# A change to a kernel

A Trainium2 kernel in Tile for eight cores. Each change is traced through the code before it is run; then its result is given, and at the end why.

## The inputs

From the reference program:

~~~python
kernel_name = 'mk_adj_resnorm_d1_adj_r2_11efc2'
_drawn_inputs = setup_float32
def setup_float32(seed: int=0):
    np.random.seed(seed)
    _w = jnp.asarray
    def _rec_inputs():
        import jax
        import jax.numpy as jnp
        _gk = jax.random.key(0)
        x = -0.0005207 + 1.001 * jax.random.normal(jax.random.fold_in(_gk, 1), (4096, 256), jnp.float32)
        _w = (1.0 + jnp.arange(4096, dtype=jnp.float32)) ** (-0.5)
        _w = _w / _w.mean()
        _pij = jnp.clip(0.00195312 * _w[:, None] * _w[None, :], 0.0, 1.0)
        _a = jax.random.uniform(jax.random.fold_in(_gk, 2), (4096, 4096)) < _pij
        _af = _a.astype(jnp.float32)
        adj = _af
        return (x, adj)
    x, adj = _rec_inputs()
    def _L0_gnn_setup():
        import jax, jax.numpy as jnp
        import numpy as np
        N = 2048
        INPUT_DIM = 256
        KEY_DIM = 64
        OUT_DIM = 256
        N_HEADS = 8
        def _xavier_normal(key, shape, gain):
            fan_in, fan_out = (shape[-2], shape[-1])
            std = gain * (2.0 / (fan_in + fan_out)) ** 0.5
            return jax.random.normal(key, shape, dtype=jnp.float32) * std
        key = jax.random.key(0)
        kx, ka, kk, kq, kv, ko = jax.random.split(key, 6)
        gain = 2.0 ** 0.5
        node_matrix = jax.random.normal(kx, (N, INPUT_DIM), dtype=jnp.float32)
        adjacency_matrix = jax.random.randint(ka, (N, N), 0, 2).astype(jnp.float32)
        Wks = _xavier_normal(kk, (N_HEADS, INPUT_DIM, KEY_DIM), gain)
        Wqs = _xavier_normal(kq, (N_HEADS, INPUT_DIM, KEY_DIM), gain)
        Wvs = _xavier_normal(kv, (N_HEADS, INPUT_DIM, KEY_DIM), gain)
        Wo = _xavier_normal(ko, (N_HEADS, KEY_DIM, OUT_DIM), gain)
        return {'node_matrix': node_matrix, 'adjacency_matrix': adjacency_matrix, 'Wks': Wks, 'Wqs': Wqs, 'Wvs': Wvs, 'Wo': Wo}
    _L0_gnn_all = _L0_gnn_setup()
    _L0_gnn_in = {k: v for k, v in _L0_gnn_all.items() if k in ('Wks', 'Wqs', 'Wvs', 'Wo')}
    del _L0_gnn_all
    return {'x': x, 'adj': adj, 'L0_gnn_Wks': _L0_gnn_in['Wks'], 'L0_gnn_Wqs': _L0_gnn_in['Wqs'], 'L0_gnn_Wvs': _L0_gnn_in['Wvs'], 'L0_gnn_Wo': _L0_gnn_in['Wo']}
def setup_float32(seed=0):
    import zlib
    import numpy as np
    out = dict(_drawn_inputs(seed))
    spreads = {}
    factors = {}
    for name, (base, spread) in spreads.items():
        noise = np.random.default_rng([zlib.crc32(name.encode()), seed]).standard_normal(out[name].shape)
        drawn = base * np.exp(spread * noise) if base else spread * noise
        out[name] = jnp.asarray(drawn.astype(out[name].dtype))
    for name, factor in factors.items():
        out[name] = (out[name] * factor).astype(out[name].dtype)
    return out
def setup_inputs():
    return {k: jnp.asarray(v).astype(jnp.bfloat16) for k, v in setup_float32(0).items()}
~~~

## The kernel

This version passes the check below.

~~~python
import ml_dtypes
import numpy as np
import concourse.bass as bass
from concourse import mybir
dt = mybir.dt
ALU = mybir.AluOpType
ACTF = mybir.ActivationFunctionType
AX = mybir.AxisListType
BF, F32, I32, U32 = dt.bfloat16, dt.float32, dt.int32, dt.uint32
BIG = 1.0e16
BLOCKS = ((0, 512, 48), (512, 1024, 40), (1536, 1024, 32), (2560, 1024, 24), (3584, 512, 16))
NCAND = sum(b[2] for b in BLOCKS)
TAKE = (11, 8, 6, 5, 2)
NREST = NCAND - 32
def input_shard_spec():
    return {}
def groups_of_rows():
    deg = np.minimum(256.0 / np.sqrt(1.0 + 8.0 * np.arange(512)), 256.0) + 1.0
    tot, cnt = np.zeros(32), np.zeros((32, 4), int)
    g, k = np.zeros(512, int), np.zeros(512, int)
    for n in range(512):
        free = [l for l in range(32) if cnt[l, n % 4] < 4]
        l = min(free, key=lambda i: (tot[i] + (16 - cnt[i].sum()) * 5.0, i))
        g[n], k[n] = l, cnt[l].sum()
        cnt[l, n % 4] += 1
        tot[l] += deg[n]
    return g, k
def constants():
    bf = ml_dtypes.bfloat16
    g, k = groups_of_rows()
    n = np.arange(512)
    ind = np.zeros((128, 4, 32), np.float32)
    ind[n % 128, n // 128, g] = 2.0 ** (k + 8)
    p = np.arange(128)
    sel = np.zeros((128, 4, 2, 8, 16), np.float32)
    for t in range(4):
        for lq in range(8):
            for kk in range(16):
                sel[p % 32 == 8 * t + lq, t, kk // 8, lq, kk] = 1
    msk = np.zeros((128, 4, 32), np.float32)
    msk[p, p // 32, :] = 1
    rep = np.zeros((128, 8, 8, 16), np.float32)
    for h in range(8):
        rep[p, p // 16, h, p % 16] = -BIG
    ident = np.eye(128, dtype=np.float32)
    bits = np.zeros((128, NCAND + 1), np.int32)
    o = 0
    for start, _, cap in BLOCKS:
        bits[:, o : o + cap] = 0x40000000 | start // 512
        o += cap
    bits[:, :NCAND] |= (p // 32 << 3)[:, None]
    bits[:, NCAND] = 1 << (p % 8)
    q = 16 * g + k
    rows = np.zeros((8, 128, 8), np.int32)
    for core in range(8):
        rows[core, q % 128, q // 128] = 8 * n + core
        rows[core, q % 128, 4 + q // 128] = n
    iota = np.zeros((128, 256), np.float32)
    iota[0] = np.arange(256)
    places = np.broadcast_to(2.0 ** (np.arange(16, dtype=np.float32) + 8), (128, 16))
    first = np.concatenate([ind.reshape(128, -1), ident, places, iota], 1).astype(bf)
    rest = np.concatenate([a.reshape(128, -1) for a in (sel, msk, rep)], 1).astype(bf)
    return first, rest, bits, rows
def kernel(tc, ins, outs):
    nc = tc.nc
    x, adj = ins["x"], ins["adj"]
    wk, wq, wv, wo = (ins["L0_gnn_" + n] for n in ("Wks", "Wqs", "Wvs", "Wo"))
    out = outs[0]
    pid = nc.partition_id()
    c_first, c_rest, c_bits, c_rows = constants()
    d_first = nc.inline_tensor(c_first, name="c_first")
    d_rest = nc.inline_tensor(c_rest, name="c_rest")
    d_bits = nc.inline_tensor(c_bits, name="c_bits")
    d_rows = nc.inline_tensor(c_rows, name="c_rows")
    adj_n = adj[:, :].rearrange("(u p r) m -> r p u m", u=4, r=8)
    out_n = out[:, :].rearrange("(n r) d -> n (r d)", r=8)
    with tc.sbuf_pool(name="per", bufs=1) as per:
        first = per.tile([128, 528], BF, name="first")
        rest = per.tile([128, c_rest.shape[1]], BF, name="rest")
        bits = per.tile([128, NCAND + 1], I32, name="bits")
        rows_i = per.tile([128, 8], I32, name="rows")
        ones = per.tile([128, 32], BF, name="ones")
        eps = per.tile([128, 1], F32, name="eps")
        A = [per.tile([128, 4, cols], BF, name=f"A{b}") for b, (_, cols, _) in enumerate(BLOCKS)]
        xq = per.tile([128, 4, 256], BF, name="xq")
        GT = per.tile([128, 2, 32, 128], BF, name="GT")
        YT = per.tile([128, 2, 8, 512], BF, name="YT")
        wq_s = per.tile([128, 2, 8, 64], BF, name="wq_s")
        wk_s = per.tile([128, 2, 8, 64], BF, name="wk_s")
        wv_s = per.tile([128, 2, 8, 64], BF, name="wv_s")
        wo_s = per.tile([128, 4, 256], BF, name="wo_s")
        nc.vector.memset(ones[:], 1.0)
        nc.vector.memset(eps[:], 1e-5)
        nc.scalar.dma_start(out=rows_i[:], in_=d_rows[bass.ds(pid, 1), :, :].rearrange("r p t -> (r p) t"))
        nc.scalar.dma_start(out=first[:], in_=d_first[:, :])
        nc.scalar.dma_start(out=bits[:], in_=d_bits[:, :])
        nc.scalar.preload_act_table_set("natural_log_exp_and_others")
        for b, (start, cols, _) in enumerate(BLOCKS):
            nc.sync.dma_start(out=A[b][:], in_=adj_n[bass.ds(pid, 1), :, :, start : start + cols])
        for w, ws in ((wq, wq_s), (wk, wk_s)):
            for c in range(2):
                nc.sync.dma_start(out=ws[:, c, :, :], in_=w[:, c * 128 : (c + 1) * 128, :].rearrange("h d k -> d h k"))
        nc.sync.dma_start(out=rest[:], in_=d_rest[:, :])
        for c in range(2):
            nc.sync.dma_start(out=wv_s[:, c, :, :], in_=wv[:, c * 128 : (c + 1) * 128, :].rearrange("h d k -> d h k"))
        nc.sync.dma_start(out=wo_s[:], in_=wo[:, :, :].rearrange("(a b) k o -> (b k) a o", b=2))
        ind = first[:, 0:128].rearrange("p (u l) -> p u l", u=4)
        ident = first[:, 128:256]
        iota = first[:, 272:528]
        sel = rest[:, 0:1024].rearrange("p (t h f) -> p t h f", t=4, h=2)
        msk = rest[:, 1024:1152].rearrange("p (s r) -> p s r", s=4)
        rep = rest[:, 1152:2176].rearrange("p (l f) -> p l f", l=8)
        bit = bits[:, NCAND : NCAND + 1]
        rows = rows_i[:].bitcast(U32)
        every = [per.tile([128, 8, 256], BF, name=f"every{t}") for t in range(4)]
        flags = per.tile([128, 8, 16], BF, name="flags")
        class Tail:
            def __init__(self, t, sb, pp):
                self.t, self.sb, self.pp = t, sb, pp
            def heads(self):
                t = self.t
                self.pz = self.pp.tile([128, 4, 128], F32, name="pz", tag="e")
                for a in range(4):
                    for b in range(2):
                        for c in range(2):
                            nc.tensor.matmul(self.pz[64 * b : 64 * b + 64, a, :], lhsT=wv_s[:, c, 2 * a + b, :], rhs=YT[:, c, 2 * a + b, 128 * t : 128 * t + 128], start=c == 0, stop=c == 1)
            def heads_out(self):
                self.ZT = self.sb.tile([128, 4, 128], BF, name="ZT", bufs=2)
                nc.scalar.copy(self.ZT[:], self.pz[:])
            def residual(self):
                self.po = self.pp.tile([128, 256], F32, name="po", tag="e")
                nc.tensor.matmul(self.po[:], lhsT=ident, rhs=xq[:, self.t, :], start=True, stop=False)
            def outputs(self):
                for a in range(4):
                    nc.tensor.matmul(self.po[:], lhsT=self.ZT[:, a, :], rhs=wo_s[:, a, :], start=False, stop=a == 3)
            def moments(self):
                st = self.sb.tile([128, 6], F32, name="bst", bufs=2)
                self.mv = self.sb.tile([128, 2], F32, name="mv", bufs=2)
                nc.vector.bn_stats(out=st[:], in_=self.po[:])
                nc.vector.bn_aggr(out=self.mv[:], in_=st[:])
            def root(self):
                self.rs = rs = self.sb.tile([128, 2], F32, name="rs", bufs=2)
                nc.scalar.activation(rs[:, 0:1], self.mv[:, 1:2], ACTF.Ln, bias=eps[:])
                nc.scalar.activation(rs[:, 1:2], rs[:, 0:1], ACTF.Exp, scale=-0.5)
            def norm(self):
                self.mine = self.sb.tile([128, 256], BF, name="mine", bufs=4)
                nc.vector.tensor_scalar(self.mine[:], self.po[:], self.mv[:, 0:1], self.rs[:, 1:2], ALU.subtract, ALU.mult)
        def send(t, mine, cc):
            cc.remote_dma_broadcast_einops(every[t][:], mine[:], remote_sem=cc.sems[t], repeat="R p f -> S p R f")
            cc.wait_inc(cc.sems[t], 16, acquire=[every[t][:]])
        stores = []
        def store(t):
            one = nc.gpsimd.indirect_dma_start(
                out=out_n, out_offset=bass.IndirectOffsetOnAxis(ap=rows[:, 4 + t : 5 + t], axis=0), in_=every[t][:].rearrange("p r d -> p (r d)"), in_offset=None
            )
            for other in stores:
                tc.declare_no_dep(one.ins, other, reason="the tiles hold different rows")
            stores.append(one.ins)
        group = [list(range(8))]
        with tc.sbuf_pool(name="fast", bufs=1) as fs, tc.psum_pool(name="fastp", bufs=2) as pp:
            with tc.collective(replica_groups=group, shared_outs=[flags[:]] + [e[:] for e in every], sems=5) as cc:
                full = attention(tc, x, pid, A, rows, xq, GT, YT, wq_s, wk_s, ind, ident, iota, ones, sel, msk, rep, bit, bits, flags, fs, pp, cc, Tail, send, store)
        with tc.If(full > 0):
            dense(tc, x, A, GT, YT, first, ident)
            with tc.sbuf_pool(name="again", bufs=1) as sb, tc.psum_pool(name="againp", bufs=2) as pp:
                with tc.collective(replica_groups=group, shared_outs=[e[:] for e in every], sems=4) as cc:
                    for t in range(4):
                        tl = Tail(t, sb, pp)
                        for stage in (tl.heads, tl.residual, tl.heads_out, tl.outputs, tl.moments, tl.root, tl.norm):
                            stage()
                        send(t, tl.mine, cc)
                stores.clear()
                for t in range(4):
                    store(t)
def attention(tc, x, pid, A, rows, xq, GT, YT, wq_s, wk_s, ind, ident, iota, ones, sel, msk, rep, bit, bits, flags, fs, pp, cc, Tail, send, store):
    nc = tc.nc
    ovf = fs.tile([128, 8], F32, name="ovf")
    idxM = fs.tile([128, 4, 32], U32, name="idxM")
    idxS = fs.tile([128, 16], U32, name="idxS")
    B4 = fs.tile([128, 4, 192], BF, name="B4")
    B0 = fs.tile([128, 512], BF, name="B0")
    cand = fs.tile([128, NCAND], F32, name="cand")
    ki = fs.tile([128, NCAND], I32, name="ki")
    km = fs.tile([128, 32], I32, name="km")
    kr = fs.tile([128, NREST], I32, name="kr")
    PSs = [fs.tile([128, 2, 128], BF, name=f"PS{i}") for i in range(4)]
    for t in PSs:
        nc.vector.memset(t[:], 0.0)
    for t in range(4):
        nc.gpsimd.indirect_dma_start(out=xq[:, t, :], out_offset=None, in_=x[:, :], in_offset=bass.IndirectOffsetOnAxis(ap=rows[:, t : t + 1], axis=0))
    for b, (start, cols, _) in enumerate(BLOCKS):
        for u in range(4):
            lo, hi = max(start, 1024 * u), min(start + cols, 1024 * u + 1024)
            if lo < hi:
                v = A[b][:, u, lo - start : hi - start].rearrange("p (n r) -> p n r", r=8)[:, :, bass.ds(pid, 1)]
                d = slice((lo - 1024 * u) // 8, (hi - 1024 * u) // 8)
                nc.vector.tensor_tensor(out=v, in0=v, in1=ident[:, d].unsqueeze(2), op=ALU.max)
    o = om = 0
    for b, (start, cols, cap) in enumerate(BLOCKS):
        n = cols // 4
        pw = pp.tile([128, 256], F32, name="pw", tag="a")
        av = A[b][:].rearrange("p u (a s e) -> p u s e a", s=4, e=8)
        io = iota.rearrange("p (e a) -> p e a", e=8)[:, :, 0 : n // 8]
        for s in range(4):
            nc.tensor.matmul(pw[32 * s : 32 * s + 32, 0:n], lhsT=ones, rhs=io, start=True, stop=False, tile_position=(0, 32 * s))
        for u in range(4):
            for s in range(4):
                keyed = nc.tensor.matmul(pw[32 * s : 32 * s + 32, 0:n], lhsT=ind[:, u, :], rhs=av[:, u, s, :, :], start=False, stop=u == 3, tile_position=(0, 32 * s))
        key = fs.tile([128, 256], F32, name="key", bufs=3)
        src = pw
        for r in range(cap // 8):
            m8 = cand[:, o + 8 * r : o + 8 * r + 8]
            nc.vector.max(out=m8, in_=src[:, 0:n])
            if r < cap // 8 - 1:
                nc.vector.match_replace(out=key[:, 0:n], in_to_replace=m8, in_values=src[:, 0:n], imm_value=-1.0)
                src = key
        (nc.scalar.copy if b < 3 else nc.vector.tensor_copy)(ki[:, o : o + cap], cand[:, o : o + cap])
        take = TAKE[b]
        for dst, at, lo, hi in ((km, om, 0, take), (kr, o - om, take, cap)):
            nc.vector.scalar_tensor_tensor(dst[:, at : at + hi - lo], ki[:, o + lo : o + hi], 5, bits[:, o + lo : o + hi], ALU.logical_shift_left, ALU.bitwise_or)
        o, om = o + cap, om + take
    nodes(nc, fs, km[:], 128, 32, "m", idxM[:, 0:1, :])
    srt = fs.tile([128, 96], I32, name="srt")
    sp = fs.tile([32, 64], I32, name="sp")
    krf, srtf, spf = kr[:].bitcast(F32), srt[:].bitcast(F32), sp[:].bitcast(F32)
    def merge(lo, hi):
        for r in range(lo, hi):
            nc.vector.max(out=srtf[:, 8 * r : 8 * r + 8], in_=krf)
            if r < 11:
                nc.vector.match_replace(out=krf, in_to_replace=srtf[:, 8 * r : 8 * r + 8], in_values=krf, imm_value=0.0)
    merge(0, 4)
    c3 = fs.tile([32, 4, 32], F32, name="c3")
    for s in range(4):
        nc.vector.tensor_copy(c3[:, s, :], srtf[32 * s : 32 * s + 32, 0:32])
    c3v = c3[:].rearrange("p s r -> p (s r)")
    for q in range(8):
        nc.vector.max(out=spf[:, 8 * q : 8 * q + 8], in_=c3v)
        if q < 8:
            nc.vector.match_replace(out=c3v, in_to_replace=spf[:, 8 * q : 8 * q + 8], in_values=c3v, imm_value=0.0)
    st = fs.tile([32, 2, 32], U32, name="st")
    nodes(nc, fs, sp[:], 32, 64, "s", st[:])
    stv = st[:].rearrange("p a (x y) -> p a x y", y=2)
    for par in range(2):
        for hi in range(2):
            d = 64 * par + 32 * hi
            spilled = nc.vector.tensor_copy(out=idxS[d : d + 32, :], in_=stv[:, hi, :, par])
    def gather(idx, name, bufs):
        t = fs.tile([128, 256], BF, name=name, bufs=bufs)
        nc.gpsimd.indirect_dma_start(out=t[:], out_offset=None, in_=x[:, :], in_offset=bass.IndirectOffsetOnAxis(ap=idx, axis=0))
        return t
    pairs = [4, 5, 6, 7, 1, 2, 3, 8, 9, 10, 11, 12, 13, 14, 15]
    members = {pr: [2 * pr, 2 * pr + 1] for pr in pairs}
    xm, xs = {}, {}
    def main_rows(prs):
        for pr in prs:
            for l in members[pr]:
                xm[l] = gather(idxM[:, 0, l : l + 1], "xm", 30)
    def spill_rows(prs):
        for pr in prs:
            xs[pr] = gather(idxS[:, pr : pr + 1], "xs", 15)
    class Pair:
        def __init__(self, pr):
            self.pr, self.gs = pr, members[pr]
        def rows(self):
            self.pt = pp.tile([128, 2, 3, 128], BF, name="ptx", tag="a")
            for c in range(2):
                for l in self.gs:
                    nc.tensor.transpose(self.pt[:, c, 2 * (l % 2), :], xm[l][:, c * 128 : c * 128 + 128], ident)
                nc.tensor.transpose(self.pt[:, c, 1, :], xs[self.pr][:, c * 128 : c * 128 + 128], ident)
        def rows_out(self):
            self.XT = fs.tile([128, 2, 3, 128], BF, name="XT", bufs=4)
            nc.scalar.copy(self.XT[:], self.pt[:])
        def scores(self):
            XTv = self.XT[:].rearrange("p c b r -> p c (b r)").rearrange("p c (g r) -> p c g r", g=2)
            self.ps = ps = pp.tile([128, 2, 192], F32, name="ps", tag="b")
            for l in self.gs:
                i = l % 2
                nc.tensor.matmul(ps[:, i, :], lhsT=GT[:, 0, l, :], rhs=XTv[:, 0, i, :], start=True, stop=False)
                m, q = (64, 0) if i else (0, 128)
                nc.tensor.matmul(ps[:, i, m : m + 128], lhsT=rep[:, l % 8, :], rhs=B4[:, l // 8, 0:128], start=False, stop=False, skip_group_check=True)
                nc.tensor.matmul(ps[:, i, q : q + 64], lhsT=rep[:, l % 8, :], rhs=B4[:, l // 8, 128:192], start=False, stop=False, skip_group_check=True)
                nc.tensor.matmul(ps[:, i, :], lhsT=GT[:, 1, l, :], rhs=XTv[:, 1, i, :], start=False, stop=True)
        def top(self):
            self.nm = fs.tile([128, 2], F32, name="nm", bufs=4)
            nc.vector.tensor_reduce(out=self.nm[:], in_=self.ps[:], axis=AX.X, op=ALU.max, negate=True)
        def exps(self):
            self.P = fs.tile([128, 2, 192], BF, name="P", bufs=4)
            self.sm = fs.tile([128, 2], F32, name="sm", bufs=4)
            for l in self.gs:
                i = l % 2
                nc.scalar.activation(self.P[:, i, :], self.ps[:, i, :], ACTF.Exp, bias=self.nm[:, i : i + 1], accum_out=self.sm[:, i : i + 1])
        def scale(self):
            P, sm = self.P, self.sm
            nc.vector.reciprocal(sm[:], sm[:])
            for l in self.gs:
                i = l % 2
                nc.vector.tensor_scalar(P[:, i, :], P[:, i, :], sm[:, i : i + 1], None, ALU.mult)
        def turn(self):
            self.pt = pp.tile([128, 3, 128], BF, name="ptp", tag="c", bufs=1)
            Pv = self.P[:].rearrange("p g r -> p (g r)")
            for i in range(3):
                nc.tensor.transpose(self.pt[:, i, :], Pv[:, 128 * i : 128 * i + 128], ident)
        def turn_out(self):
            self.PT = fs.tile([128, 2, 128], BF, name="PT", bufs=3)
            self.PS = PSs[self.pr % 4]
            nc.vector.tensor_copy(out=self.PT[:], in_=self.pt[:, 0:3:2, :])
            for l in self.gs:
                i = l % 2
                nc.vector.tensor_copy(out=self.PS[64 * i : 64 * i + 64, i, :], in_=self.pt[64 * i : 64 * i + 64, 1, :])
        def sums(self):
            self.py = pp.tile([128, 2, 2, 128], F32, name="py", tag="d", bufs=1)
            for l in self.gs:
                i = l % 2
                for c in range(2):
                    nc.tensor.matmul(self.py[:, i, c, :], lhsT=xm[l][:, c * 128 : c * 128 + 128], rhs=self.PT[:, i, :], start=True, stop=False)
                    nc.tensor.matmul(self.py[:, i, c, :], lhsT=xs[self.pr][:, c * 128 : c * 128 + 128], rhs=self.PS[:, i, :], start=False, stop=True)
        def sums_out(self):
            dst = YT[:, :, :, 32 * self.pr + 16 * 0:32 * self.pr + 32].rearrange("p c h (g k) -> p (c h) g k", k=16)
            src = self.py[:].rearrange("p g c (h k) -> p (c h) g k", k=16)
            (nc.vector.tensor_copy if self.pr % 2 else nc.scalar.copy)(dst, src)
    class Heavy:
        def __init__(self, l, n):
            self.l, self.n = l, n
            self.xg = [xm[l]] + [gather(idxM[:, i, l : l + 1], f"xg{l}{i}", 1) for i in range(1, n)]
        def rows(self):
            self.pt = pp.tile([128, 2, 4, 128], BF, name="ptx0", tag="a")
            for c in range(2):
                for i in range(self.n):
                    nc.tensor.transpose(self.pt[:, c, i, :], self.xg[i][:, c * 128 : c * 128 + 128], ident)
        def rows_out(self):
            self.XT = fs.tile([128, 2, 4, 128], BF, name="XT0", bufs=2)
            nc.scalar.copy(self.XT[:, :, 0 : self.n, :], self.pt[:, :, 0 : self.n, :])
        def scores(self):
            w = 128 * self.n
            self.pw = pp.tile([128, 512], F32, name="ps0", tag="b")
            self.ps = self.pw[:, 0:w]
            for c in range(2):
                nc.tensor.matmul(self.ps, lhsT=GT[:, c, self.l, :], rhs=self.XT[:, c, 0 : self.n, :], start=c == 0, stop=False)
            nc.tensor.matmul(self.ps, lhsT=rep[:, self.l, :], rhs=B0[:, 0:w], start=False, stop=True)
        def top(self):
            self.nm = fs.tile([128, 1], F32, name="nm0", bufs=2)
            nc.vector.tensor_reduce(out=self.nm[:], in_=self.ps, axis=AX.X, op=ALU.max, negate=True)
        def exps(self):
            self.sm = fs.tile([128, 1], F32, name="sm0", bufs=2)
            self.Pw = fs.tile([128, 512], BF, name="P0", bufs=2)
            self.P = self.Pw[:, 0 : 128 * self.n]
            nc.scalar.activation(self.P, self.ps, ACTF.Exp, bias=self.nm[:], accum_out=self.sm[:])
        def scale(self):
            nc.vector.reciprocal(self.sm[:], self.sm[:])
            nc.vector.tensor_scalar(self.P, self.P, self.sm[:], None, ALU.mult)
        def turn(self):
            self.pt = pp.tile([128, 4, 128], BF, name="ptp0", tag="c", bufs=1)
            for i in range(self.n):
                nc.tensor.transpose(self.pt[:, i, :], self.P[:, 128 * i : 128 * i + 128], ident)
        def turn_out(self):
            self.PT = fs.tile([128, 4, 128], BF, name="PT0", bufs=2)
            nc.vector.tensor_copy(out=self.PT[:, 0 : self.n, :], in_=self.pt[:, 0 : self.n, :])
        def sums(self):
            self.py = pp.tile([128, 2, 128], F32, name="py0", tag="d", bufs=1)
            for c in range(2):
                for i in range(self.n):
                    nc.tensor.matmul(self.py[:, c, :], lhsT=self.xg[i][:, c * 128 : c * 128 + 128], rhs=self.PT[:, i, :], start=i == 0, stop=i == self.n - 1)
        def sums_out(self):
            nc.scalar.copy(YT[:, :, :, 16 * self.l : 16 * self.l + 16].rearrange("p c h k -> p (c h) k"), self.py[:].rearrange("p c (h k) -> p (c h) k", k=16))
    with tc.issue_after(spilled.ins):
        pb = pp.tile([128, 4, 128], F32, name="pb", tag="c", bufs=1)
        spread(nc, fs, km[:], 128, 32, sel, msk, pb, "m")
        unset(nc, fs, pb[:], bit, B4[:, :, 0:128], [128, 4, 128], "m")
        pb = pp.tile([128, 4, 64], F32, name="pb2", tag="c", bufs=1)
        spread(nc, fs, sp[:], 32, 64, sel, None, pb, "s")
        unset(nc, fs, pb[:], bit, B4[:, :, 128:192], [128, 4, 64], "s")
    with tc.issue_after(keyed.ins):
        wkT = fs.tile([128, 4, 2, 128], BF, name="wkT")
        xqT = fs.tile([128, 2, 512], BF, name="xqT")
        QT = fs.tile([128, 4, 512], BF, name="QT")
        for c in range(2):
            pt = pp.tile([128, 4, 128], BF, name="pt2", tag="e")
            for a in range(4):
                nc.tensor.transpose(pt[:, a, :], wk_s[:, c, 2 * a : 2 * a + 2, :].rearrange("p a b -> p (a b)"), ident)
            nc.scalar.copy(wkT[:, :, c, :], pt[:])
        for c in range(2):
            pt = pp.tile([128, 4, 128], BF, name="pxt", tag="be"[c])
            for t in range(4):
                nc.tensor.transpose(pt[:, t, :], xq[:, t, 128 * c : 128 * c + 128], ident)
            nc.scalar.copy(xqT[:, c, :], pt[:].rearrange("p t q -> p (t q)"))
        for a in range(4):
            pq = pp.tile([128, 512], F32, name="pq", tag="be"[a % 2])
            for c in range(2):
                nc.tensor.matmul(pq[:], lhsT=wq_s[:, c, 2 * a : 2 * a + 2, :].rearrange("p a b -> p (a b)"), rhs=xqT[:, c, :], start=c == 0, stop=c == 1)
            nc.scalar.mul(QT[:, a, :], pq[:], 0.125)
        for h in range(8):
            d = 64 * (h % 2)
            for c in range(2):
                pg = pp.tile([128, 512], F32, name="pg", tag="be"[c])
                nc.tensor.matmul(pg[:], lhsT=wkT[d : d + 64, h // 2, c, :], rhs=QT[d : d + 64, h // 2, :], start=True, stop=True)
                nc.scalar.copy(GT[:, c, :, 16 * h : 16 * h + 16], pg[:].rearrange("p (l k) -> p l k", k=16))
    def heavy_masks():
        nc.scalar.copy(B0[:, 0:128], B4[:, 0, 0:128])
        pb = pp.tile([128, 3, 128], F32, name="pb3", tag="c", bufs=1)
        for i in range(3):
            spread(nc, fs, srt[:, 32 * i : 32 * i + 32], 128, 32, sel, msk, pb[:, i : i + 1, :], "m", ts=(0,))
        unset(nc, fs, pb[:], bit, B0[:, 128:512].rearrange("p (a b) -> p a b", a=3), [128, 3, 128], "x")
    def overflow():
        o = 0
        for b, (_, _, cap) in enumerate(BLOCKS):
            o += cap
            nc.vector.tensor_scalar(ovf[:, b : b + 1], cand[:, o - 1 : o], 256.0, None, ALU.is_ge)
        n = BLOCKS[4][1] // 4
        nc.vector.match_replace(out=key[:, 0:n], in_to_replace=cand[:, NCAND - 8 :], in_values=key[:, 0:n], imm_value=-1.0)
        nc.vector.tensor_reduce(out=ovf[:, 5:6], in_=key[:, 0:n], axis=AX.X, op=ALU.max)
        nc.vector.tensor_scalar(ovf[:, 4:5], ovf[:, 5:6], 256.0, None, ALU.is_ge)
        lim = float(np.array([0x40000000 | 1 << 13], np.int32).view(np.float32)[0])
        nc.vector.tensor_scalar(ovf[:, 5:6], srtf[:, 95:96], lim, None, ALU.is_ge)
        nc.vector.tensor_scalar(ovf[:, 6:7], srtf[:, 32:33], lim, None, ALU.is_ge)
        for s in range(4):
            nc.vector.tensor_scalar(ovf[32 * s : 32 * s + 2, 6:7], srtf[32 * s : 32 * s + 2, 64:65], lim, None, ALU.is_ge)
            nc.vector.memset(ovf[32 * s : 32 * s + 1, 6:7], 0.0)
        nc.vector.memset(ovf[:, 7:8], 0.0)
        left = fs.tile([32, 1], F32, name="left")
        nc.vector.tensor_reduce(out=left[:], in_=c3v, axis=AX.X, op=ALU.max)
        nc.vector.tensor_scalar(ovf[0:32, 7:8], left[:], lim, None, ALU.is_ge)
        nc.vector.memset(ovf[0:2, 7:8], 0.0)
        flag = fs.tile([128, 16], BF, name="flag")
        nc.vector.memset(flag[:], 0.0)
        nc.vector.tensor_reduce(out=flag[:, 0:1], in_=ovf[:], axis=AX.X, op=ALU.max)
        return flag
    with tc.issue_after(spilled.ins):
        merge(4, 12)
        nodes(nc, fs, srt[:], 128, 96, "x", idxM[:, 1:4, :])
        heavy_masks()
        flag = overflow()
    E = mybir.EngineType
    with tc.manual_schedule(engines={E.PE, E.Activation, E.DVE, E.Pool}):
        main_rows(pairs[0:5])
        spill_rows(pairs[0:4])
        main_rows(pairs[5:7])
        spill_rows(pairs[4:7])
        for l in range(2):
            xm[l] = gather(idxM[:, 0, l : l + 1], f"xg{l}0", 1)
        heavies = [Heavy(0, 4), Heavy(1, 3)]
        for pr in pairs[7:15]:
            main_rows([pr])
            spill_rows([pr])
            if pr == pairs[9]:
                cc.remote_dma_broadcast_einops(flags[:], flag[:], remote_sem=cc.sems[4], repeat="R p f -> S p R f")
                cc.wait_inc(cc.sems[4], 16, acquire=[flags[:]])
        items = [Pair(pr) for pr in pairs[0:7]] + heavies + [Pair(pr) for pr in pairs[7:15]]
        tails = {3: Tail(1, fs, pp), 8: Tail(0, fs, pp), 12: Tail(2, fs, pp), 16: Tail(3, fs, pp)}
        n = len(items)
        for k in range(-2, n + 8):
            it = lambda j: items[j] if 0 <= j < n else None
            if t := tails.get(k - 5):
                t.heads_out()
            if t := tails.get(k - 6):
                t.moments()
            if t := tails.get(k - 7):
                t.norm()
            if a := it(k):
                a.scores()
            if a := it(k + 2):
                a.rows()
            if a := it(k - 4):
                a.sums_out()
            if a := it(k - 1):
                a.scale()
            if a := it(k):
                a.top()
            if a := it(k + 2):
                a.rows_out()
            if a := it(k - 2):
                a.turn()
            if a := it(k - 3):
                a.sums()
            if a := it(k):
                a.exps()
            if a := it(k - 2):
                a.turn_out()
            if t := tails.get(k - 4):
                t.heads()
                t.residual()
            if t := tails.get(k - 5):
                t.outputs()
            if t := tails.get(k - 6):
                t.root()
            if k == 11:
                send(1, tails[3].mine, cc)
                store(1)
            if k == 16:
                send(0, tails[8].mine, cc)
                store(0)
                fr = fs.tile([128, 1], BF, name="fr")
                nc.vector.tensor_reduce(out=fr[:], in_=flags[:, :, 0], axis=AX.X, op=ALU.max)
                pov = pp.tile([1, 1], F32, name="pov", tag="c", bufs=1)
                nc.tensor.matmul(pov[:], lhsT=fr[:], rhs=ones[:, 0:1], start=True, stop=True)
                ovi = fs.tile([1, 1], I32, name="ovi")
                nc.vector.tensor_copy(out=ovi[:], in_=pov[:])
            if k == 20:
                send(2, tails[12].mine, cc)
                store(2)
        send(3, tails[16].mine, cc)
        store(3)
    return nc.values_load(ovi[0:1, 0:1], min_val=0, max_val=128)
def nodes(nc, pool, keys, p, n, tag, dst):
    t1 = pool.tile([p, n], I32, name="t1" + tag)
    t2 = pool.tile([p, n], I32, name="t2" + tag)
    t3 = pool.tile([p, n], I32, name="t3" + tag)
    nc.vector.tensor_scalar(t1[:], keys, 7, 9, ALU.bitwise_and, ALU.logical_shift_left)
    nc.vector.tensor_scalar(t2[:], keys, 10, 7, ALU.logical_shift_right, ALU.bitwise_and)
    nc.vector.scalar_tensor_tensor(t3[:], keys, 0x3F8, t2[:], ALU.bitwise_and, ALU.bitwise_or)
    nc.vector.tensor_tensor(out=t1[:], in0=t1[:], in1=t3[:], op=ALU.add)
    nc.vector.transpose(out=dst.rearrange("p a l -> p (a l)"), in_=t1[:].bitcast(U32))
def spread(nc, pool, keys, p, n, sel, msk, dst, tag, ts=(0, 1, 2, 3)):
    wb = pool.tile([p, 2, n], I32, name="wb" + tag, bufs=2)
    nc.vector.tensor_scalar(wb[:, 0, :], keys, 13, 255, ALU.logical_shift_right, ALU.bitwise_and)
    nc.vector.tensor_scalar(wb[:, 1, :], keys, 21, 255, ALU.logical_shift_right, ALU.bitwise_and)
    if msk is None:
        w = pool.tile([p, 2, n], BF, name="w" + tag)
        nc.vector.tensor_copy(out=w[:], in_=wb[:])
    else:
        w = pool.tile([p, 2, 4 * n], BF, name="w" + tag, bufs=2)
        for i in range(2):
            nc.vector.tensor_tensor(
                out=w[:, i, :].rearrange("p (s r) -> p s r", s=4),
                in0=wb[:, i, :].unsqueeze(1).to_broadcast([p, 4, n]),
                in1=msk,
                op=ALU.mult,
            )
    for j, t in enumerate(ts):
        for i in range(2):
            nc.tensor.matmul(dst[:, j, :], lhsT=sel[0:p, t, i, :], rhs=w[:, i, :], start=i == 0, stop=i == 1)
def unset(nc, pool, src, bit, dst, shape, tag):
    a = pool.tile(shape, I32, name="ua" + tag)
    nc.scalar.copy(a[:], src)
    nc.vector.tensor_scalar(a[:], a[:], bit, None, ALU.bitwise_and)
    nc.vector.tensor_scalar(dst, a[:], 0.0, None, ALU.is_equal)
def dense(tc, x, A, GT, YT, first, ident):
    nc = tc.nc
    with tc.sbuf_pool(name="dn", bufs=1) as dn, tc.psum_pool(name="dnp", bufs=2) as pp:
        X = dn.tile([128, 32, 256], BF, name="X")
        XT = dn.tile([128, 2, 4096], BF, name="dXT")
        nc.sync.dma_start(out=X[:], in_=x[:, :].rearrange("(c p) d -> p c d", p=128))
        perm = dn.tile([128, 4, 512], BF, name="perm")
        nc.vector.tensor_tensor(
            out=perm[:].rearrange("p u (l k) -> p (u l) k", k=16),
            in0=first[:, 0:128].unsqueeze(2).to_broadcast([128, 128, 16]),
            in1=first[:, 256:272].unsqueeze(1).to_broadcast([128, 128, 16]),
            op=ALU.is_equal,
        )
        for a in A:
            nc.vector.tensor_scalar(a[:], a[:], -1.0, None, ALU.add)
        for half in range(2):
            for b in range(8):
                pt = pp.tile([128, 4, 128], BF, name="dpt")
                for i in range(4):
                    nc.tensor.transpose(pt[:, i, :], X[:, 4 * b + i, half * 128 : half * 128 + 128], ident)
                nc.vector.tensor_copy(out=XT[:, half, 512 * b : 512 * b + 512], in_=pt[:].rearrange("p a b -> p (a b)"))
        S = dn.tile([128, 4096], F32, name="dS")
        P = dn.tile([128, 4096], BF, name="dP")
        PT = dn.tile([128, 32, 128], BF, name="dPT")
        R = dn.tile([128, 4, 8, 16], BF, name="dR")
        mx8 = dn.tile([128, 8], F32, name="mx8")
        nm = dn.tile([128, 1], F32, name="dnm")
        sm = dn.tile([128, 1], F32, name="dsm")
        with tc.For_i(0, 32, 1) as l:
            sl = perm[:].rearrange("p u (l k) -> p u l k", k=16)[:, :, bass.ds(l, 1), :]
            for u in range(4):
                nc.vector.tensor_scalar(R[:, u, :, :], sl[:, u, :, :].to_broadcast([128, 8, 16]), BIG, None, ALU.mult)
            for b in range(8):
                a, o = next((A[i], 512 * b - s) for i, (s, w, _) in enumerate(BLOCKS) if s <= 512 * b < s + w)
                ps = pp.tile([128, 512], F32, name="dps")
                for c in range(2):
                    nc.tensor.matmul(ps[:], lhsT=GT[:, c, bass.ds(l, 1), :].rearrange("p a f -> p (a f)"), rhs=XT[:, c, 512 * b : 512 * b + 512], start=c == 0, stop=False)
                for u in range(4):
                    nc.tensor.matmul(ps[:], lhsT=R[:, u, :, :].rearrange("p h k -> p (h k)"), rhs=a[:, u, o : o + 512], start=False, stop=u == 3)
                nc.scalar.copy(S[:, 512 * b : 512 * b + 512], ps[:])
                nc.vector.reduce_max(out=mx8[:, b : b + 1], in_=ps[:], axis=AX.X)
            nc.vector.tensor_reduce(out=nm[:], in_=mx8[:], axis=AX.X, op=ALU.max, negate=True)
            nc.scalar.activation(P[:], S[:], ACTF.Exp, bias=nm[:], accum_out=sm[:])
            nc.vector.reciprocal(sm[:], sm[:])
            nc.vector.tensor_scalar(P[:], P[:], sm[:], None, ALU.mult)
            for b in range(8):
                pt = pp.tile([128, 4, 128], BF, name="dpt")
                for i in range(4):
                    nc.tensor.transpose(pt[:, i, :], P[:, (4 * b + i) * 128 : (4 * b + i + 1) * 128], ident)
                nc.vector.tensor_copy(out=PT[:, 4 * b : 4 * b + 4, :], in_=pt[:])
            py = pp.tile([128, 2, 128], F32, name="dpy")
            for c in range(2):
                for b in range(32):
                    nc.tensor.matmul(py[:, c, :], lhsT=X[:, b, c * 128 : c * 128 + 128], rhs=PT[:, b, :], start=b == 0, stop=b == 31)
            for c in range(2):
                nc.vector.tensor_copy(
                    out=YT[:, c, :, :].rearrange("p h (l k) -> p h l k", k=16)[:, :, bass.ds(l, 1), :],
                    in_=py[:, c, :].rearrange("p (h l k) -> p h l k", l=1, k=16),
                )
~~~

## The check

Each version is built for the chip and then run in the instruction-level simulator with its race detector on. The run must end, and the outputs must be finite and agree with the reference within bounds. A version can fail by a data race, a semaphore race, a deadlock, NaN or inf, wrong values, a read of memory that it has not written, or a refusal by the build. The simulator fills memory that was never written with NaN and refuses most reads of bytes that still belong to an earlier tile. Tile gives a tile its slot at its first write; tiles of one tag take their slots in the order in which the code first writes them, while other ready work may be reordered; a deadlock over slots is found when the kernel is built.

## Change 1, to the kernel above

~~~diff
--- before.py
+++ after.py
@@ -66,7 +66,6 @@
     x, adj = ins["x"], ins["adj"]
     wk, wq, wv, wo = (ins["L0_gnn_" + n] for n in ("Wks", "Wqs", "Wvs", "Wo"))
     out = outs[0]
-    pid = nc.partition_id()
     c_first, c_rest, c_bits, c_rows = constants()
     d_first = nc.inline_tensor(c_first, name="c_first")
     d_rest = nc.inline_tensor(c_rest, name="c_rest")
@@ -91,13 +90,14 @@
         wo_s = per.tile([128, 4, 256], BF, name="wo_s")
         nc.vector.memset(ones[:], 1.0)
         nc.vector.memset(eps[:], 1e-5)
-        nc.scalar.dma_start(out=rows_i[:], in_=d_rows[bass.ds(pid, 1), :, :].rearrange("r p t -> (r p) t"))
         nc.scalar.dma_start(out=first[:], in_=d_first[:, :])
         nc.scalar.dma_start(out=bits[:], in_=d_bits[:, :])
+        pid = nc.partition_id()
+        nc.scalar.dma_start(out=rows_i[:], in_=d_rows[bass.ds(pid, 1), :, :].rearrange("r p t -> (r p) t"))
         nc.scalar.preload_act_table_set("natural_log_exp_and_others")
         for b, (start, cols, _) in enumerate(BLOCKS):
             nc.sync.dma_start(out=A[b][:], in_=adj_n[bass.ds(pid, 1), :, :, start : start + cols])
-        for w, ws in ((wq, wq_s), (wk, wk_s)):
+        for w, ws in ((wk, wk_s), (wq, wq_s)):
             for c in range(2):
                 nc.sync.dma_start(out=ws[:, c, :, :], in_=w[:, c * 128 : (c + 1) * 128, :].rearrange("h d k -> d h k"))
         nc.sync.dma_start(out=rest[:], in_=d_rest[:, :])
@@ -378,22 +378,26 @@
             for a in range(4):
                 nc.tensor.transpose(pt[:, a, :], wk_s[:, c, 2 * a : 2 * a + 2, :].rearrange("p a b -> p (a b)"), ident)
             nc.scalar.copy(wkT[:, :, c, :], pt[:])
-        for c in range(2):
-            pt = pp.tile([128, 4, 128], BF, name="pxt", tag="be"[c])
-            for t in range(4):
-                nc.tensor.transpose(pt[:, t, :], xq[:, t, 128 * c : 128 * c + 128], ident)
-            nc.scalar.copy(xqT[:, c, :], pt[:].rearrange("p t q -> p (t q)"))
-        for a in range(4):
-            pq = pp.tile([128, 512], F32, name="pq", tag="be"[a % 2])
-            for c in range(2):
-                nc.tensor.matmul(pq[:], lhsT=wq_s[:, c, 2 * a : 2 * a + 2, :].rearrange("p a b -> p (a b)"), rhs=xqT[:, c, :], start=c == 0, stop=c == 1)
-            nc.scalar.mul(QT[:, a, :], pq[:], 0.125)
-        for h in range(8):
-            d = 64 * (h % 2)
-            for c in range(2):
-                pg = pp.tile([128, 512], F32, name="pg", tag="be"[c])
-                nc.tensor.matmul(pg[:], lhsT=wkT[d : d + 64, h // 2, c, :], rhs=QT[d : d + 64, h // 2, :], start=True, stop=True)
-                nc.scalar.copy(GT[:, c, :, 16 * h : 16 * h + 16], pg[:].rearrange("p (l k) -> p l k", k=16))
+        for t in (1, 0, 2, 3):
+            pt = pp.tile([128, 2, 128], BF, name="pxt", tag="b")
+            for c in range(2):
+                nc.tensor.transpose(pt[:, c, :], xq[:, t, 128 * c : 128 * c + 128], ident)
+            nc.scalar.copy(xqT[:, :, 128 * t : 128 * t + 128], pt[:])
+            pq = pp.tile([128, 4, 128], F32, name="pq", tag="e")
+            for a in range(4):
+                for c in range(2):
+                    nc.tensor.matmul(pq[:, a, :], lhsT=wq_s[:, c, 2 * a : 2 * a + 2, :].rearrange("p a b -> p (a b)"), rhs=xqT[:, c, 128 * t : 128 * t + 128], start=c == 0, stop=c == 1)
+            nc.scalar.mul(QT[:, :, 128 * t : 128 * t + 128], pq[:], 0.125)
+            for i in range(4):
+                c, hh = i % 2, i // 2
+                pg = pp.tile([128, 4, 128], F32, name="pg", tag="be"[i % 2])
+                for j in range(4):
+                    h = 4 * hh + j
+                    d = 64 * (h % 2)
+                    nc.tensor.matmul(pg[:, j, :], lhsT=wkT[d : d + 64, h // 2, c, :], rhs=QT[d : d + 64, h // 2, 128 * t : 128 * t + 128], start=True, stop=True)
+                nc.scalar.copy(
+                    GT[:, c, 8 * t : 8 * t + 8, 64 * hh : 64 * hh + 64].rearrange("p l (h k) -> p h l k", k=16), pg[:].rearrange("p h (l k) -> p h l k", k=16)
+                )
     def heavy_masks():
         nc.scalar.copy(B0[:, 0:128], B4[:, 0, 0:128])
         pb = pp.tile([128, 3, 128], F32, name="pb3", tag="c", bufs=1)
~~~

### Trace

1. The hunks, in order.
   - `pid = nc.partition_id()` moves below the loads of `first` and `bits`.
   - The load of `rows_i` moves to third on the ACT queue.
   - The weight loads on the SP queue swap order: `wk_s` now comes before `wq_s`.
   - The projection block under `issue_after(keyed.ins)` is recut by row tile `t` in (1, 0, 2, 3). It touches `xqT`, `QT`, `GT`, the PSUM tags "b" and "e", and the tiles `pxt` [128,2,128] BF, `pq` [128,4,128] F32 and `pg` [128,4,128] F32.

2. Is `pid` read before its new definition? The lines above it build the constants, `adj_n`, `out_n` and the tiles, and none of them uses `pid`. Its first uses are the `d_rows` load directly below, the `adj_n[bass.ds(pid, 1), ...]` loads, and the argument to `attention`. All of these come later, so the name is bound in time.

3. Do the moved loads leave a reader without a writer? `rows_i` is read through `rows` by the gathers into `xq` and by `store`, both traced later. `ident`, `ind` and `bits` come from the same ACT loads as before. `wk_s` and `wq_s` are each still filled by two DMAs before any matmul names them. Tile follows these as read-after-write dependencies, so only the timing changes.

4. Are the transposes and `xqT` right? First trip, t=1: `pt[:, c, :]` receives xq[:, 1, 128c:128c+128] transposed, for c=0 and c=1. The copy fills `xqT[:, :, 128:256]` with shape [128,2,128], equal to `pt`. The next trip fills columns 0:128 and the last fills 384:512. `pxt` holds 2·128·2 = 512 bytes, inside one bank. Its dtype is BF, as the transpose's input dtype requires. Every slice read by `pq` in trip t was written in trip t.

5. `pq` holds 4·128·4 = 2048 bytes, exactly one bank. Four accumulation groups share it. Does a later `start` destroy an earlier sum? The order is a=0 c=0, a=0 c=1, a=1 c=0, and so on. The Trainium skill's PSUM page says that `first_mm` clears bits over the whole bank but leaves the data. By then the previous group is complete, so its data stays. Contraction runs over all 128 partitions, so all eight matmuls use the same full-height row tile. The scaled copy writes `QT[:, :, 128t:128t+128]` as [128,4,128], which matches.

6. Values of `GT`. For t=1, i=2: c=0, hh=1, h=4..7. `pg[:, j, :]` has 128 columns, read as l=0..7, k=0..15. The destination is `GT[:, 0, 8:16, 64:128]` viewed as p h l k, so element (j, l, k) lands in group 8+l at 64+16j+k. The earlier code put head h of query column 16l+k at `GT[:, c, l, 16h+k]`, and 16·(4+j) = 64+16j. The last trip covers groups 24..31. Together the trips cover c, both halves and all 32 groups. Both patterns have three free dims, and the copy reads PSUM on ACT, which is legal. The values agree.

7. Slots. Tags "b" and "e" each have two buffers. One trip writes in the order: `pxt` in b, `pq` in e, then `pg` in b, e, b, e. That is three tiles of each tag per trip and twelve over the loop, after two `pt2` tiles in "e". Could a tile wait on a later one? `pg` number 2 needs the slot of `pxt`, which is freed by the `xqT` copy, and `pq` needs that copy too. Every release depends only on earlier instructions. The scores' "b" tiles and the tails' "e" tiles follow. No cycle appears.

8. Which part of the array do the `pg` matmuls use? The line is `lhsT=wkT[d : d + 64, h // 2, c, :], rhs=QT[d : d + 64, h // 2, ...]` with `d = 64 * (h % 2)`. For i=0: j=0 reads partitions 0..63, j=1 reads 64..127, j=2 reads 0..63, j=3 reads 64..127. Contraction is 64 deep, so even j sit on row tile 0 and odd j on row tile 64. All four write output partitions 0..127 of one `pg`: columns 0:128, 128:256, 256:384 and 384:512 of a single 2 KiB bank.

9. Does anything order j=0 before j=1? They write disjoint columns, and nothing in the loop stands between them. Both are on TensorE, with no other engine's instruction to wait for. The operands `wkT` and `QT` are ready for both at once. The skill's PSUM page says that different row tiles cannot access the same bank at the same time and that software must synchronise them. It gives a measured collision error at four or more fp32 columns per matmul, and here each writes 128. The matmuls start and complete in program order, but different row groups run concurrently, so issue order does not keep the two writes apart. Tile adds only queue order between two TensorE instructions.

10. Did the previous form have this pairing? There, `pg` was allocated inside the `for c` loop for every head, so one tile held the output of one matmul from one row tile. Heads 0 and 1 used different live tiles, hence different banks, and reuse of a slot waited for the ACT copy. That separation and wait are gone inside the new `for j` loop. The pairing recurs in every `pg`: 4 trips · 4 tiles, with three adjacent changes of row tile each.

11. Other shared banks, for contrast. `heads` writes `pz` at column tiles 64·b with full contraction. The `pw` matmuls use column tiles 32·s with disjoint partitions. Neither mixes row tiles in one bank.

12. Weighing. The indexing, shapes, slots and moved loads all hold. The one fault found is the unordered writes by row tiles 0 and 64 into one `pg` bank and the same quadrants, met first in trip t=1, i=0, j=0 against j=1. It follows from the adjacent instructions themselves. The forecast is a PSUM bank conflict reported as a data race; the remaining doubt is whether the race detector models row tiles within TensorE.

Verdict before the run: it fails with a data race (chance of passing: 27 in 100).

### Result

The version failed with a data race.

~~~text
concourse.bass_interp.WorkerRaceCondition: Worker process crashed during simulation: 1 (exit code 1), 2 (exit code 1), 3 (exit code 1), 4 (exit code 1), 5 (exit code 1), 6 (exit code 1), 7 (exit code 1), 8 (exit code 1)
Worker 1 raised bass_rust.PsumBankConflict: PSUM bank conflict (core 0): PE WRITE(pg_470) and the earlier PE WRITE(pg_470) both use PSUM bank 6, partitions 0-31, and nothing orders them: the earlier instruction is PE instruction #238 and engine PE is only synchronized with PE instructions through #236. PSUM collision: two Tensor Engine matmuls from different row tiles (stationary operands at SBUF partitions 0 and 64, tiling mode 64x128) write the same PSUM bank quadrant (partitions 0-127 and 0-127) without ordering. The PE array runs different row tiles of one tiling mode concurrently; on trn2 [cut]
Prior Instruction I-471 :  PE Matmult wait:S[Activation_88]>=7 out=[dt.float32@pg_470_set:[[512, 128], [1, 128]]] in=[dt.bfloat16@QT_443_set+128:[[2048, 64], [1, 128]], dt.bfloat16@wkT_441_set:[[1024, 64], [1, 128]]] start_tensor_calc=True stop_tensor_calc=True tile_size=(64, 128) tile_position=(0, 0) ldweights=False  layer=timed_kernel
Current Instruction I-472 :  PE Matmult out=[dt.float32@pg_470_set+128:[[512, 128], [1, 128]]] in=[dt.bfloat16@QT_443_set+131200:[[2048, 64], [1, 128]], dt.bfloat16@wkT_441_set+65536:[[1024, 64], [1, 128]]] start_tensor_calc=True stop_tensor_calc=True tile_size=(64, 128) tile_position=(64, 0) ldweights=False  layer=timed_kernel
Prior Instruction Traceback:
File "kernel.py", line 162, in kernel
full = attention(tc, x, pid, A, rows, xq, GT, YT, wq_s, wk_s, ind, ident, iota, ones, sel, msk, rep, bit, bits, flags, fs, pp, cc, Tail, send, store)
File "kernel.py", line 397, in attention
nc.tensor.matmul(pg[:, j, :], lhsT=wkT[d : d + 64, h // 2, c, :], rhs=QT[d : d + 64, h // 2, 128 * t : 128 * t + 128], s
~~~

## Trying a fix

Steps 8 to 10 found this fault: I-471 at tile_position (0, 0) and I-472 at (64, 0) are the j=0 and j=1 matmuls, both writing `pg_470` in bank 6. A repair must keep each `pg` on one row tile, so its heads need one parity.

~~~diff
--- before.py
+++ after.py
@@ -393,9 +393,9 @@
                 pg = pp.tile([128, 4, 128], F32, name="pg", tag="be"[i % 2])
                 for j in range(4):
-                    h = 4 * hh + j
+                    h = 2 * j + hh
                     d = 64 * (h % 2)
                     nc.tensor.matmul(pg[:, j, :], lhsT=wkT[d : d + 64, h // 2, c, :], rhs=QT[d : d + 64, h // 2, 128 * t : 128 * t + 128], start=True, stop=True)
                 nc.scalar.copy(
-                    GT[:, c, 8 * t : 8 * t + 8, 64 * hh : 64 * hh + 64].rearrange("p l (h k) -> p h l k", k=16), pg[:].rearrange("p h (l k) -> p h l k", k=16)
+                    GT[:, c, 8 * t : 8 * t + 8, :].rearrange("p l (h q k) -> p q h l k", q=2, k=16)[:, hh, :, :, :], pg[:].rearrange("p h (l k) -> p h l k", k=16)
                 )
     def heavy_masks():
~~~

With `h = 2 * j + hh`, `d` is 64·hh for all four matmuls of one `pg`, so its bank sees one row tile. The next tile of a slot waits for the ACT copy. Head 2j+hh lands at column 32j+16hh+k, which is 16h+k, and the copy keeps three free dims. Tile count and slots are unchanged. The remaining risk is a later fault in the recut order, which the early stop hid. Chance of passing: 88 in 100.

The patched version passed the check.

The run confirms the patch (not run on a chip), values of `GT` included. It cures the fault: all four matmuls of a `pg` share one row tile, with no wait added and the recut by `t` kept. "A repair must keep each `pg` on one row tile" is too strong: an ordering wait between matmuls of different row tiles would also serve. Nor do heads have to be regrouped by parity: one `pg` per matmul also keeps each tile on one row tile. No other place needs mending, and no hunk was tested alone.

## Why change 1 failed

The deciding rule is on the Trainium skill's PSUM page and in the message: different row tiles of one tiling mode may not write one bank and quadrant at once, disjoint columns included, and software must order them. Before the change each `pg` held one matmul, so neighbouring heads had different banks and a reused slot waited for the ACT copy. A chip would be harmed: the page measured error 1004 at four or more fp32 columns per matmul, and these write 128.

The trace in hindsight. The forecast was right. Steps 8 and 9 decided it, and they hold, as do the counts in steps 7 and 10: three tiles of each tag per trip, 16 `pg` tiles, three changes of row tile in each.

The result settles the doubt in step 12: the detector does model row tiles within TensorE. The patched version keeps the lines of steps 4 and 5, so its run bears them out. Step 6 rests on the code alone, since the failing run stopped first and the repair replaced the head numbering and the copy's view.

To carry over. When matmuls that contract over fewer than 128 partitions are packed into one PSUM bank, list the start partition of each stationary operand. If two unordered matmuls into one bank and quadrant start at different row tiles, they can collide even at disjoint columns.
